# A change to a kernel

A Trainium2 kernel in raw Bass. Each change is traced through the code before it is run; then its result is given, and at the end why.

## The inputs

From the reference program:

~~~python
kernel_name = 'mk_flamingo_gated_d2_seqx_r4_6a84ba'
~~~

The reference program's inputs, by name, type and shape:

~~~text
x: float32 [16, 128, 256]
ctx_1024: float32 [16, 128, 256]
mask_BxSxS2_ff1: float32 [16, 128, 128]
g_xattn: float32 [2]
g_ffn: float32 [2]
L0_xattn_igate_w: float32 [8, 768]
L0_xattn_igate_b: float32 [8]
L0_xattn_fgate_w: float32 [8, 768]
L0_xattn_fgate_b: float32 [8]
L0_xattn_ln_scale: float32 [256]
L0_ffn_router_w: float32 [8, 256]
L0_ffn_expert_bias: float32 [8]
L0_ffn_w1: float32 [8, 512, 256]
L0_ffn_w3: float32 [8, 512, 256]
L0_ffn_w2: float32 [8, 256, 512]
L0_ffn_sw1: float32 [2, 512, 256]
L0_ffn_sw3: float32 [2, 512, 256]
L0_ffn_sw2: float32 [2, 256, 512]
L1_xattn_Wq: float32 [256, 256]
L1_xattn_bq: float32 [256]
L1_xattn_Wk: float32 [256, 256]
L1_xattn_bk: float32 [256]
L1_xattn_Wv: float32 [256, 256]
L1_xattn_bv: float32 [256]
L1_ffn_router_w: float32 [16, 256]
L1_ffn_correction_bias: float32 [16]
L1_ffn_gate_w: float32 [16, 256, 64]
L1_ffn_up_w: float32 [16, 256, 64]
L1_ffn_down_w: float32 [16, 64, 256]
L1_ffn_shared_gate_w: float32 [512, 256]
L1_ffn_shared_up_w: float32 [512, 256]
L1_ffn_shared_down_w: float32 [256, 512]
~~~

## The kernel

This version passes the check below. Parts that the changes do not touch are left out, as marked.

~~~python
from contextlib import ExitStack
import math
import numpy as np
import concourse.bass as bass
from concourse import mybir
F32 = mybir.dt.float32
F32R = mybir.dt.float32r
U32 = mybir.dt.uint32
I32 = mybir.dt.int32
ALU = mybir.AluOpType
ACT = mybir.ActivationFunctionType
AX = mybir.AxisListType
ds = bass.ds
B, S, D = 16, 128, 256
KT = D // 128
T = B * S
CH = 4
NCH = B // CH
NH0, DH0 = 8, 32
NH1, DH1 = 16, 16
HID = 512
HT = HID // 128
E0, NSH0 = 8, 2
# ... lines 24 to 30 left out
CELL_EPS = 1e-6
ROOT0 = math.sqrt(DH0)
BIG = 1e30
# ... lines 34 to 40 stand in the diff
for _name, _n in (("ID", 128), ("PEN", 128), ("BD0", 4), ("PAR", 2), ("REV", 16), ("EPS", 1), ("LNR", 1), ("ONE", 1),
                  ("TRI", 128), ("ONES", 128), ("KEEP", 128), ("STEP", B), ("TILE", NT)):
    C[_name] = _cols
    _cols += _n
C_ID, C_PEN, C_BD0, C_PAR, C_REV, C_EPS, C_LNR, C_ONE, C_TRI, C_ONES, C_KEEP, C_STEP, C_TILE = C.values()
C_END = _cols
def front(nc, X, XNT, ctxT_all, val, cst, small, loads, wg, bg, xn, AT, ET, m_dram, v_loaded, expo0, mrow1, m_first):
    half = CH // 2
    with ExitStack() as ctx:
        sb = lambda n, s, d=F32: ctx.enter_context(nc.sbuf_tensor("g_" + n, s, d))
        numbers = []
        def sem(n):
            handle = ctx.enter_context(nc.semaphore("g_" + n))
            numbers.append(handle.num)
            return handle
        pb = lambda n: ctx.enter_context(nc.psum_tensor("g_" + n, [128, 512], F32))
# ... lines 57 to 64 left out
        turned = [[pb(f"tp{p}{k}") for k in range(KT)] for p in range(2)]
        gate_ps, tok_ps, row_ps, back_ps = pb("gate_ps"), pb("tok_ps"), pb("row_ps"), pb("back_ps")
        x_loaded, ctx_loaded = [sem(f"x_loaded{c}") for c in range(NCH)], sem("ctx_loaded")
        cst_loaded, w_loaded, small_loaded = sem("cst_loaded"), sem("w_loaded"), sem("small_loaded")
# ... lines 69 to 77 left out
        block = ctx.enter_context(nc.Block())
        @block.sync
        def _(sp):
            x, ctxT, ctx_dram, consts = loads
            part = lambda c: slice(c * CH, (c + 1) * CH)
            tokens = lambda c: slice(c * 512, (c + 1) * 512)
# ... lines 84 to 87 left out
            sp.dma_start(wg_sb[:], wg).then_inc(w_loaded, 16)
            sp.dma_start(bg_sb[:], bg).then_inc(w_loaded, 16)
            for c in range(NCH):
                sp.dma_start(ctxT_all[:, :, tokens(c)], ctxT[:, :, tokens(c)]).then_inc(ctx_loaded, 16)
            for dst, src in small:
                sp.dma_start(dst, src).then_inc(small_loaded, 16)
# ... lines 94 to 103 left out
        def _(pool):
            pool.wait_ge(w_loaded, 32)
# ... lines 106 to 248 left out
def cell(nc, X, XNT, ctxT_all, val, v_loaded, m_dram, cst, AT, ET, g_in, g_tanh, lns, ln_tanh, tiles, h, hmv, hstd,
# ... lines 250 to 252 left out
    PIECES = 8
    EARLY = 5
    with ExitStack() as ctx:
        sb = lambda n, s, d=F32: ctx.enter_context(nc.sbuf_tensor("c_" + n, s, d))
        sem = lambda n: ctx.enter_context(nc.semaphore("c_" + n))
        two = lambda f, n, *a: [f(f"{n}{p}", *a) for p in range(2)]
        one_col = sb("one_col", [128, KT, DH0])
        oT = two(sb, "oT", [128, KT + 1, 128])
# ... lines 261 to 263 left out
        score = ctx.enter_context(nc.psum_tensor("c_score", [128, 4 * 512], F32))
# ... lines 265 to 271 left out
        block = ctx.enter_context(nc.Block())
        def wait(eng, counter, value):
            if value > 0:
                eng.wait_ge(counter, value)
# ... lines 276 to 329 left out
        def _(pe):
# ... lines 331 to 341 left out
            def values(i):
                pe.wait_ge(cmat_ready, i + 1)
                for q in range(2):
                    s = 2 * i + q
                    if i == 0:
                        pe.wait_ge(v_loaded, 16)
                        pe.wait_ge(ones_ready, 1)
                    wait(pe, oT_ready, s - 1)
                    for k in range(KT):
                        for r in range(4):
                            n = 4 * k + r
                            pe.matmul(pvT[q][32 * r:32 * r + 32, k * 128:(k + 1) * 128], val[:, s, n * DH0:(n + 1) * DH0],
                                      cmat[i % 2][:, q, k, r], start=True, stop=True, skip_group_check=True)
                    for x in range(2):
                        for r in range(4):
                            n = 2 * r + x
                            last = pe.matmul(pvT[q][32 * r:32 * r + 32, KT * 128:(KT + 1) * 128], one_col[:, x],
                                             cmat[i % 2][:, q, n // 4, n % 4], start=(x == 0), stop=(x == 1),
                                             skip_group_check=True)
                    last.then_inc(pv_ready, 1)
            def turn_back(i):
                wait(pe, h_ready, i)
                for q in range(2):
                    pe.wait_ge(oT_ready, 2 * i + q + 1)
                    for k in range(KT + 1):
                        at = q * D + k * 128 if k < KT else 512 + q * 128
# ... lines 368 to 377 left out
        def _(act):
            act.activation(g_tanh[:], g_in[:], ACT.Tanh).then_inc(tanh_ready, 1)
            def keep_out(i):
                for q in range(2):
                    act.wait_ge(pv_ready, 2 * i + q + 1)
                    wait(act, back_ready, i)
                    act.copy(oT[q][:].rearrange("p k t -> p (k t)"), pvT[q][:, 0:(KT + 1) * 128]).then_inc(oT_ready, 1)
            for i in range(PAIRS):
                wait_expo(act, i)
                wait(act, cmat_ready, i - 1)
                for q in range(2):
                    for k in range(KT):
                        for r in range(4):
                            at = (2 * i + q) * NH0 + 4 * k + r
# ... lines 392 to 455 left out
def attention_tiles(nc):
    t = {}
    with ExitStack() as ctx:
        def sb(n, s, d=F32, on=ctx):
            t[n] = on.enter_context(nc.sbuf_tensor("a_" + n, s, d))
# ... lines 461 to 465 left out
        for n, shape in (("bq4", [128, KT]), ("bkm", [128, 2, KT]), ("bvt", [128, D]), ("nmx0", [128, 4, 4]), ("nmx1", [128, 4, 4]),
                         ("rs", [128, NH1]), ("stats2", [128, B, 6]), ("mean_var2", [128, B, 2]), ("std2", [128, B]),
                         ("rstd2", [128, B]), ("shift2", [128, B])):
# ... lines 469 to 478 left out
        sb("rw_raw", [128, KT * E1])
        sb("rw", [128, 2, KT, E1], F32R)
# ... lines 481 to 484 left out
        sb("eb", [128, E1])
# ... lines 486 to 490 left out
            sb(n, [128, CH, G1])
        sb("largest", [128, CH, 8])
# ... lines 493 to 515 stand in the diff
    U = NB1 * HT
    NU = NCH * U
    PREP0 = B - CH - 1
    with ExitStack() as ctx:
        sem = lambda n: sems.enter_context(nc.semaphore("a_" + n))
        pb = lambda n, k=1: ctx.enter_context(nc.psum_tensor("a_" + n, [128, 512 * k], F32))
        two = lambda f, n, *a: [f(f"{n}{p}", *a) for p in range(2)]
        pair = lambda n: [t[n + "0"], t[n + "1"]]
        XNT, hi, lo, w, bqk, bq4, bkm, bv, bvt, rs, picked = (
            t[n] for n in ("XNT", "hi", "lo", "w", "bqk", "bq4", "bkm", "bv", "bvt", "rs", "picked"))
        stats2, mean_var2, std2, rstd2, shift2 = (t[n] for n in ("stats2", "mean_var2", "std2", "rstd2", "shift2"))
        rw_raw, rw, stats, mean_var, std, rstd, shift, eb = (
# ... lines 528 to 534 left out
        prT, oT, xn = [t[f"prT{g}"] for g in range(4)], t["oT"], t["xn"]
        raw, cb, hhi, hlo = pair("raw"), pair("cb"), pair("hhi"), pair("hlo")
# ... lines 537 to 543 left out
        turned = two(pb, "turned")
# ... lines 545 to 552 left out
        gate = [score[:, 1024 * q:1024 * q + 512] for q in range(2)]
        up = [score[:, 1024 * q + 512:1024 * q + 1024] for q in range(2)]
        y_bank = [turned[0], turned[1], out_ps]
        raw_loaded, rw_loaded, split_done = two(sem, "raw_loaded"), sem("rw_loaded"), sem("split_done")
# ... lines 557 to 559 left out
        xn_turned, hi_ready, lo_ready = sem("xn_turned"), sem("hi_ready"), sem("lo_ready")
        logits_ready, sum_ready, sig_ready = sem("logits_ready"), sem("sum_ready"), sem("sig_ready")
        comb_ready, comb_turned, comb_kept, comb_stored = (sem("comb_ready"), sem("comb_turned"), sem("comb_kept"),
                                                           sem("comb_stored"))
        cb_loaded, cb_used = two(sem, "cb_loaded"), two(sem, "cb_used")
        gu_ready, gu_free, silu_ready = sem("gu_ready"), sem("gu_free"), sem("silu_ready")
        hid_ready, hhi_ready, hlo_ready = sem("hid_ready"), sem("hhi_ready"), sem("hlo_ready")
        h_used, y_free, stored = sem("h_used"), sem("y_free"), sem("stored")
# ... lines 568 to 580 left out
        nth = {part: n + 1 for n, part in enumerate(parts)}
# ... lines 582 to 594 left out
        def wait_bank(eng, part):
            at = lambda part_: bank_nth.get(part_, 7)
# ... lines 597 to 603 left out
        def wait(eng, counter, value):
            if value > 0:
                eng.wait_ge(counter, value)
# ... lines 607 to 615 left out
        def _(sp):
            for p in range(2):
                sp.wait_ge(y_stored[p], 16 * ((NT + 1 - p) // 2))
# ... lines 619 to 623 left out
            sp.dma_start(rw_raw[:], rw_dram.rearrange("p k e -> p (k e)")).then_inc(rw_loaded, 16)
            sp.dma_start(eb[:], eb_dram.rearrange("(o n) -> o n", o=1).broadcast_to([128, E1])).then_inc(rw_loaded, 16)
            sp.dma_start(raw[0][:], w1_dram[0]).then_inc(raw_loaded[0], 16)
            for c in range(2, NCH):
                p = c % 2
                sp.wait_ge(proj_ready, nth[(c - 2, "v", 1)])
# ... lines 630 to 757 left out
            def values(s, g):
                c, j = s // CH, s % CH
                if g == 0:
                    wait_kept(pe, (c, "v", j // 2))
                    wait(pe, o_ready, s)
                wait_prT(pe, s, g)
                for i in range(4):
                    head = 8 * (i // 2) + 2 * g + i % 2
                    last = pe.matmul(out_ps[32 * i:32 * i + 32, g * 128:(g + 1) * 128], v1[c % 2][:, j, head],
                                     prT[g][:, i], start=True, stop=True, skip_group_check=True)
                last.then_inc(pv_ready, 1)
# ... lines 769 to 1051 left out
        def _(dve):
# ... lines 1053 to 1236 left out
            def last_block_lo(third):
                dve.wait_ge(block_hi, 1 if third == 0 else 2)
                cols = slice(third * WN // 3, (third + 1) * WN // 3)
                dve.tensor_tensor(blocks[2][1][:, cols], raw[1][:, cols], blocks[2][0][:, cols].bitcast(F32), ALU.subtract
                                  ).then_inc(block_lo, 1)
            def hidden(u):
                c, n = u // U, u % U
                b, ht, q = n // HT, n % HT, u % 2
                if b == 0:
                    dve.wait_ge(silu_ready, u + 1)
                    dve.tensor_tensor(hid[q], act_g[q], up[q], ALU.mult).then_inc(gu_free, 1)
                else:
# ... lines 1249 to 1255 left out
                    dve.wait_ge(silu_ready, u + 1)
                    dve.tensor_tensor(hid[q], hid[q], act_g[q], ALU.mult).then_inc(gu_free, 1)
                dve.drain().then_inc(hid_ready, 1)
                dve.wait_ge(hhi_ready, u + 1)
                dve.tensor_tensor(hlo[q][:], hid[q], hhi[q][:].bitcast(F32), ALU.subtract).then_inc(hlo_ready, 1)
            def add_chunk(c):
                dve.wait_ge(h_used, (c + 1) * U)
                for j in range(CH):
# ... lines 1264 to 1266 left out
                    if j % 2 == 1:
                        last.then_inc(y_free, 1)
# ... lines 1269 to 1352 left out
def top1(dve, src, oh, mx, rev, shape):
# ... lines 1354 to 1359 left out
    dve.drain()
    dve.tensor_reduce(mx, oh, AX.X, ALU.max)
# ... lines 1362 to 1368 stand in the diff
    HALF = CH // 2
    LATE = (2, 3)
    with ExitStack() as ctx:
        sb = lambda n, s, d=F32: ctx.enter_context(nc.sbuf_tensor("f_" + n, s, d))
# ... lines 1373 to 1386 stand in the diff
        N = B * E0
        lg, oh0, oh1, l2 = (raw1[:, N * n:N * (n + 1)].rearrange("p (s b e) -> p s b e", s=B, b=1) for n in range(4))
        chosen, total, running, pos, over = (raw1[:, N * n:N * (n + 1)].rearrange("p (e s) -> p e s", e=E0) for n in range(4, 9))
        lgT = raw1[0:NCH * E0, WN - 512:WN]
        ended = raw1[0:1, N * 9:N * 9 + NT * E0].rearrange("p (i e) -> p i e", i=NT)
# ... lines 1392 to 1395 left out
        gate, up = two(pb, "gate"), two(pb, "up")
        y_bank = [pb(f"y{n}") for n in range(3)]
        choice = pb("choice")
        turned = [choice, y_bank[2]]
# ... lines 1400 to 1403 left out
        hi_ready, lo_ready = sem("hi_ready"), sem("lo_ready")
        logits_ready, logits_kept, logits_turned, logits_taken = (sem("logits_ready"), sem("logits_kept"), sem("logits_turned"),
# ... lines 1406 to 1408 left out
        choice_done = sem("choice_done")
        slots_ready, weights_ready = sem("slots_ready"), sem("weights_ready")
        scattered, scattered2 = two(sem, "scattered"), two(sem, "scattered2")
# ... lines 1412 to 1418 stand in the diff
        gate_cols = lambda k, ht: slice(k * HID + ht * 128, k * HID + (ht + 1) * 128)
        up_cols = lambda k, ht: slice((KT + k) * HID + ht * 128, (KT + k) * HID + (ht + 1) * 128)
        down_cols = lambda ht: slice(2 * KT * HID + ht * D, 2 * KT * HID + (ht + 1) * D)
# ... lines 1422 to 1441 stand in the diff
                pool.wait_ge(hn_ready, LATE.index(c) + 1)
                for s in range(c * CH, (c + 1) * CH):
                    last = pool.tensor_tensor(X[:, s, :], X[:, s, :], h[:, s, :], ALU.add)
                last.then_inc(added, 1)
            def homes(k, part):
                at = slice(part * B // 2, (part + 1) * B // 2)
                pool.tensor_copy(XN[:, at, D:D + 1].bitcast(I32), home[:, k, at].rearrange("p (s o) -> p s o", o=1))
                pool.tensor_copy(XN[:, at, D + 1:D + 2], slot_weight[:, at, k:k + 1])
            def scatter(k, s, done):
                pool.indirect_dma_start(xg_dram, bass.IndirectOffsetOnAxis(ap=slots[:, k, s:s + 1], axis=0),
                                        XN[:, s, :], None).then_inc(done, 16)
# ... lines 1453 to 1458 left out
            pool.wait_ge(slots_blank, 16)
# ... lines 1460 to 1471 left out
        def _(pe):
            def turn(c, half):
                pe.wait_ge(xn_dve, c + 1)
                pe.wait_ge(xn_act, c + 1)
                wait(pe, lo_ready, 2 * c)
                for k in range(KT):
                    for j in range(HALF):
                        at = k * 256 + j * 128
                        last = pe.transpose(turned[half][:, at:at + 128], XN[:, c * CH + half * HALF + j, k * 128:(k + 1) * 128],
                                            cst[:, C_ID:C_ID + 128])
# ... lines 1482 to 1492 stand in the diff
                pe.wait_ge(logits_kept, 1)
                for j in range(CH):
                    last = pe.transpose(choice[:, j * NCH * E0:(j + 1) * NCH * E0], lgT[:, j * 128:(j + 1) * 128],
                                        cst[0:NCH * E0, C_ID:C_ID + NCH * E0])
# ... lines 1497 to 1504 left out
            def gate_up(u):
                c, n = u // U, u % U
                b, ht, q = n // HT, n % HT, u % 2
                wait(pe, gu_free, u - 1)
                if n == 0:
                    pe.wait_ge(lo_ready, 2 * c + 2)
# ... lines 1511 to 1522 stand in the diff
                b, ht, q = n // HT, n % HT, u % 2
                whi, wlo = shared[b]
                for part, h_, ready in ((0, hhi, hhi_ready), (1, hlo, hlo_ready)):
                    pe.wait_ge(ready, u + 1)
                    for j in range(CH):
                        use = 2 * c + j // 2
                        if n == 0 and part == 0 and j % 2 == 0:
                            if use == 2:
                                pe.wait_ge(lo_ready, 2 * NCH)
                            wait(pe, y_free, use - 2)
# ... lines 1533 to 1537 left out
                last.then_inc(h_used, 1)
# ... lines 1539 to 1555 left out
        def _(act):
# ... lines 1557 to 1565 left out
            def normalise(c):
                act.wait_ge(shift_ready, c + 1)
                for s in range(c * CH + HALF, (c + 1) * CH):
                    last = act.activation(XN[:, s, 0:D], X[:, s, :], ACT.Identity, bias=shift[:, s:s + 1],
                                          scale=rstd[:, s:s + 1])
# ... lines 1571 to 1581 stand in the diff
                act.copy(hhi[u % 2][:], hid_of(u)).then_inc(hhi_ready, 1)
            def block1_hi(half):
# ... lines 1584 to 1589 stand in the diff
            normalise(0)
            keep_hi(0, 0)
            keep_hi(0, 1)
            block1_hi(1)
            deviation(1, 2)
# ... lines 1595 to 1600 stand in the diff
                    deviation(2, 4)
                elif u == 12:
                    act.wait_ge(diff_ready, 1)
# ... lines 1604 to 1611 left out
        def _(dve):
# ... lines 1613 to 1626 left out
            def normalise(c):
# ... lines 1628 to 1633 left out
                for s in range(c * CH, c * CH + HALF):
                    last = dve.scalar_tensor_tensor(XN[:, s, 0:D], X[:, s, :], mean_var[:, s, 0:1],
                                                    rstd[:, s:s + 1].broadcast_to([128, D]), ALU.subtract, ALU.mult)
# ... lines 1637 to 1645 stand in the diff
            flat = lambda a: a[:].rearrange("p s b e -> p (s b e)")
            cols = lambda a: a[:].rearrange("p e s -> p (e s)")
            def block1_lo(third):
                dve.wait_ge(block_hi, 1 if third == 0 else 2)
                cols = slice(third * WN // 3, (third + 1) * WN // 3)
                dve.tensor_tensor(shared[1][1][:, cols], raw1[:, cols], shared[1][0][:, cols].bitcast(F32), ALU.subtract
                                  ).then_inc(block_lo, 1)
            def logits():
                dve.wait_ge(logits_ready, 1)
                dve.tensor_scalar(lgT[:], choice[0:NCH * E0, :], eb[0:NCH * E0], None, ALU.add).then_inc(logits_kept, 1)
# ... lines 1656 to 1714 left out
            def experts_of_tiles():
# ... lines 1716 to 1723 left out
                dve.tensor_copy(tile_expert[:], expert_c[:]).then_inc(choice_done, 1)
# ... lines 1725 to 1731 left out
                dve.drain()
                dve.tensor_tensor(slot_weight[:, :, 1:2], slot_weight[:, :, 0:1], e2[:], ALU.mult).then_inc(weights_ready, 1)
# ... lines 1734 to 1740 stand in the diff
                dve.wait_ge(hhi_ready, u + 1)
                dve.scalar_tensor_tensor(hlo[q][:], hid_of(u), 1.0, hhi[q][:].bitcast(F32), ALU.mult, ALU.subtract).then_inc(hlo_ready, 1)
            def add_half(c, half):
                dve.wait_ge(h_used, (c + 1) * U)
                for j in range(half * HALF, (half + 1) * HALF):
                    last = dve.scalar_tensor_tensor(X[:, c * CH + j, :],
# ... lines 1747 to 1752 stand in the diff
            statistics(0)
            normalise(0)
# ... lines 1755 to 1758 left out
            for u in range(NU):
# ... lines 1760 to 1799 left out
                    positions()
                elif u == 13:
# ... lines 1802 to 1816 stand in the diff
        pb = lambda n: ctx.enter_context(nc.psum_tensor("t_" + n, [128, 512], F32))
# ... lines 1818 to 1833 stand in the diff
            if not isinstance(value, int) or value > 0:
                eng.wait_ge(counter, value)
        def over(eng, body):
            body(0, 0, 1)
            body(1, 1, 2 - 1)
            pairs = (NT - 5) // 2
# ... lines 1840 to 1844 left out
        inside = lambda i, n: not isinstance(i, int) or i < n
        @block.sync
        def _(sp):
            def load(i, p, nth):
                wait(sp, xt_ready, i - 1)
                wait(sp, dest_ready, i - 1)
                sp.dma_start(x[p][:], xg_dram[ds(i * 128, 128), :]).then_inc(x_loaded[p], 16)
                if isinstance(i, int) and i == NT - 1:
                    for dst, src, loaded in later:
                        sp.dma_start(dst, src).then_inc(loaded, 16)
            sp.wait_ge(h_used, LAST_FIRST_BLOCK)
            over(sp, load)
        @block.gpsimd
        def _(pool):
            def send(i, p, nth):
                pool.wait_ge(y_ready, i + 1)
                pool.sem_inc(sent, 1)
                pool.indirect_dma_start(y_dram, bass.IndirectOffsetOnAxis(ap=dest[p][:, 0:1].bitcast(U32), axis=0), y[p][:],
                                        None).then_inc(y_stored[p], 16)
            over(pool, send)
        @block.tensor
        def _(pe):
            def turn_x(i, p, nth):
                pe.wait_ge(x_loaded[p], nth * 16)
                wait(pe, xT_ready, i)
                for k in range(KT):
# ... lines 1871 to 1885 stand in the diff
                for h in range(HT):
                    last = pe.transpose(h_turned[:, h * 128:(h + 1) * 128], hid[p][:, h * 128:(h + 1) * 128],
                                        cst[:, C_ID:C_ID + 128])
                last.then_inc(ht_ready, 1)
            def down(i, p, e):
                if isinstance(i, int) and i == 0:
                    pe.wait_ge(y_free, 2 * NCH)
                pe.wait_ge(hidT_ready, i + 1)
                wait(pe, y_ready, i - 1)
                for h in range(HT):
                    at = 2 * KT * HID + h * D
                    last = pe.matmul(y_ps[p][:, 0:D], hidT[p][:, h], W[:, ds(e, 1), at:at + D],
                                     start=(h == 0), stop=(h == HT - 1))
                last.then_inc(down_ready, 1)
            expert = lambda i: pe.value_load(tile_expert[0:1, ds(i, 1)], min_val=0, max_val=E0 - 1)
            def body(i, p, nth):
# ... lines 1902 to 1938 stand in the diff
                dve.wait_ge(up_ready, i + 1)
                wait(dve, ht_ready, i - 1)
                dve.tensor_tensor(hid[p][:], act_g[p][:], up[p][:], ALU.mult).then_inc(hid_ready, 1)
                wait(dve, y_stored[p], (nth - 1) * 16)
# ... lines 1943 to 1950 left out
            dve.wait_ge(h_used, NSH0 * HT * NCH)
# ... lines 1952 to 1955 left out
def program(nc, x, ctx_in, ctxT, mask, consts, token_homes, blank_rows, g_xattn, g_ffn, wg, bg, ln_scale, rw0, eb0, w0,
            wqkv, bqk, bv, rw1, eb1, w1, out):
    m_dram = nc.dram_tensor("m_rows", (128, 128), F32, kind="Internal").ap()
    xg_dram = nc.dram_tensor("slot_tokens", (NT * 128, D + 2), F32, kind="Internal").ap()
    y_dram = nc.dram_tensor("outputs", (2 * T + NT * 128, D), F32, kind="Internal").ap()
    comb_dram = nc.dram_tensor("comb_rows", (NCH * E1 * CH, 128), F32, kind="Internal").ap()
    with ExitStack() as ctx:
        sb = lambda n, s, d=F32: ctx.enter_context(nc.sbuf_tensor(n, s, d))
        X = sb("X", [128, B, D])
        cst = sb("cst", [128, C_END])
        g_in = sb("g_in", [128, 4])
        g_tanh = sb("g_tanh", [128, 4])
        slots_blank, v_loaded = ctx.enter_context(nc.semaphore("p_slots_blank")), ctx.enter_context(nc.semaphore("p_v_loaded"))
        t = attention_tiles(nc)
        y_stored, k_loaded, m_loaded = ([ctx.enter_context(nc.semaphore(f"p_{n}{p}")) for p in range(2)]
                                        for n in ("y_stored", "k_loaded", "m_loaded"))
        w_loaded, ones_ready = (ctx.enter_context(nc.semaphore(n)) for n in ("p_w_loaded", "p_ones_ready"))
        later = [(t["w"][:], wqkv.rearrange("w p k n -> p w k n"), w_loaded), (t["bqk"][:], bqk, w_loaded),
# ... lines 1974 to 1977 left out
        with ExitStack() as ctx1:
            sb1 = lambda n, s, d=F32: ctx1.enter_context(nc.sbuf_tensor(n, s, d))
            W = sb1("W", [128, E0, WN])
            slots, slot_weight = sb1("slots", [128, 2, B], U32), sb1("slot_weight", [128, B, 2])
            tile_expert = sb1("tile_expert", [1, NT], I32)
# ... lines 1983 to 1989 stand in the diff
            raw = W[:, E0 - 1, :]
            with ExitStack() as ctx2:
# ... lines 1992 to 2001 stand in the diff
                    XNT, AT, ET = sb0("XNT0", [128, KT, T]), sb0("AT", [128, 128]), sb0("ET", [128, 128])
                    ctxT_all, val = sb0("ctxT_all", [128, KT, T]), sb0("val", [128, B, D])
                    row = lambda a, n: a.rearrange("(o n) -> o n", o=1).broadcast_to([128, n])
                    small = [(g_in[:, 0:2], row(g_xattn, 2)), (g_in[:, 2:4], row(g_ffn, 2)), (lns[:], row(ln_scale, D)),
                             (home[:], token_homes), (eb[:], eb0), (rw_raw[:], rw0.rearrange("p k e -> p (k e)"))]
                    dead = front(nc, X, XNT, ctxT_all, val, cst, small, (x, ctxT, ctx_in, consts), wg, bg, h, AT[:], ET[:],
                                 m_dram, v_loaded, cell_tiles[1][0], cell_tiles[0][1], m_first)
                    cell(nc, X, XNT, ctxT_all, val, v_loaded, m_dram, cst, AT, ET, g_in, g_tanh, lns, ln_tanh, cell_tiles,
# ... lines 2010 to 2028 stand in the diff
    c = np.zeros((128, C_END), np.float32)
    p = np.arange(128)
# ... lines 2031 to 2048 left out
def kernel(**inputs):
# ... lines 2050 to 2062 left out
    w0 = [ffn_block(a["L0_ffn_sw1"][i].T, a["L0_ffn_sw3"][i].T, a["L0_ffn_sw2"][i].T) for i in range(NSH0)]
# ... lines 2064 to 2071 left out
    bqk = _np.stack([a["L1_xattn_" + n].reshape(KT, 128).T for n in ("bq", "bk")], axis=1)
# ... lines 2073 to 2094 left out
~~~

## The check

Each version is built for the chip and then run in the instruction-level simulator with its race detector on. The run must end, and the outputs must be finite and agree with the reference within bounds. A version can fail by a data race, a semaphore race, a deadlock, NaN or inf, wrong values, a read of memory that it has not written, or a refusal by the build. The simulator fills memory that was never written with NaN and refuses most reads of bytes that still belong to an earlier tile. The race detector takes semaphore waits and drains, with what follows from them, as order. Queue order serves between TensorE's matmuls and transposes, except in the row-tile case below; on another engine it does not order a compute instruction's write after an earlier compute instruction's read, whatever the distance. It also counts as data races, when nothing orders them, two engines on one PSUM bank and 32-partition quadrant, reads included; two matmuls from different row tiles of one tiling mode into one bank and quadrant; and two Pool instructions in which different Q7 cores both read or both write the same 16 partitions, the cores being counted from each operand's start partition. A wait on an engine's compute instruction covers its earlier compute instructions. Most reads of SBUF or PSUM bytes last written under another tensor's name are refused, padding included.

## Change 1, to the kernel above

~~~diff
--- before.py
+++ after.py
@@ -34,7 +34,8 @@
 WN = 6 * HID
 RW = (2 * NCH - 1) * E0
 DOWN_COLS = 4 * HID
-LATE_COLS = 3 * HID
+LATE_COLS = WN - HID
+BELOW_MIDDLE = 8456
 LAST_FIRST_BLOCK = NSH0 * HT * NCH - HT
 NT = 2 * T // 128 + E0 - 1
 _cols, C = 0, {}
@@ -493,23 +494,27 @@
         sb("one", [128, CH, 1])
         sb("one2", [128, CH, 1])
         with ExitStack() as room:
-            for n, shape in (("kbd1", [128, KT, 2, CH, 128]), ("qT0", [128, KT, CH, 128]), ("qT1", [128, KT, CH, 128]),
-                             ("kbd0", [128, KT, 2, CH, 128]), ("keyT1", [128, KT, CH, 128]), ("keyT0", [128, KT, CH, 128]),
-                             ("v10", [128, CH, NH1, 32]), ("v11", [128, CH, NH1, 32]), ("sc0", [128, 4, 4, 128]),
-                             ("sc1", [128, 4, 4, 128]), ("pen0", [128, CH, 128]), ("pen1", [128, CH, 128]),
-                             ("pr0", [128, 4, 4, 128]), ("pr1", [128, 4, 4, 128]), ("w", [128, 3, KT, D]), ("prT3", [128, 4, 128]),
-                             ("oT", [128, 4, 128]), ("o_sb0", [128, D]), ("o_sb1", [128, D]), ("bv", [128, D]), ("bqk", [128, 2, KT])):
+            for n, shape in (("kbd1", [128, KT, 2, CH, 128]), ("qT1", [128, KT, CH, 128]), ("qT0", [128, KT, CH, 128]),
+                             ("kbd0", [128, KT, 2, CH, 128]), ("sc0", [128, 4, 4, 128]), ("sc1", [128, 4, 4, 128]),
+                             ("pr0", [128, 4, 4, 128]), ("pr1", [128, 4, 4, 128]), ("prT3", [128, 4, 128]),
+                             ("oT", [128, 4, 128]), ("o_sb0", [128, D]), ("o_sb1", [128, D]),
+                             ("keyT1", [128, KT, CH, 128]), ("keyT0", [128, KT, CH, 128]),
+                             ("v10", [128, CH, NH1, 32]), ("v11", [128, CH, NH1, 32]), ("pen0", [128, CH, 128]),
+                             ("pen1", [128, CH, 128]), ("w", [128, 3, KT, D]), ("bv", [128, D]), ("bqk", [128, 2, KT])):
                 sb(n, shape, F32, room)
         for n in ("hhi0", "hhi1", "hlo0", "hlo1"):
             sb(n, [128, 512], F32R)
-        for n in ("act_g0", "act_g1", "hid0", "hid1"):
+        for n in ("act_g0", "act_g1"):
             sb(n, [128, 512])
         sb("raw1", [128, WN])
+        sb("block2hi", [128, WN], F32R)
+        sb("block2lo", [128, WN], F32R)
+        sb("between", [128, 2048 + 4 * 512 + 512])
         sb("xn", [128, CH, D])
         sb("cb0", [128, HT, 512])
         sb("cb1", [128, HT, 512])
-        sb("block2hi", [128, WN], F32R)
-        sb("block2lo", [128, WN], F32R)
+        for n in ("hid0", "hid1"):
+            sb(n, [128, 512])
     return t
 def attention_feed_forward(nc, block, sems, X, t, ctxT_dram, mask_dram, cst, tanh_col, rw_dram, eb_dram, w1_dram, comb_dram, out, tanh1_col,
                            y_dram, y_stored, w_loaded, k_loaded, m_loaded, ones_ready):
@@ -1362,7 +1367,7 @@
     dve.drain()
     dve.tensor_tensor(oh, oh, bc(mx), ALU.is_equal)
     dve.drain()
-def shared_feed_forward(nc, block, sems, X, XN, plain, W, w_dram, under_tokens, raw1, raw1_loaded, shared, rw, eb, h, hstd, cst, home, slots_blank,
+def shared_feed_forward(nc, block, sems, X, XN, plain, W, W_hi, x_halves, w_dram, under_tokens, raw1, raw1_loaded, shared, rw, eb, h, hstd, cst, home, slots_blank,
                         xg_dram, slots, slot_weight, tile_expert, tanh_col):
     U = NSH0 * HT
     NU = NCH * U
@@ -1373,14 +1378,11 @@
         sem = lambda n: sems.enter_context(nc.semaphore("f_" + n))
         pb = lambda n: ctx.enter_context(nc.psum_tensor("f_" + n, [128, 512], F32))
         two = lambda f, n, *a: [f(f"{n}{p}", *a) for p in range(2)]
-        with nc.sbuf_tensor("f_plain2", [128, 3 * 512], F32) as plain2:
-            pass
-        xhi, xlo = sb("xhi", [128, KT, T], F32R), sb("xlo", [128, KT, T], F32R)
         hhi, hlo = two(sb, "hhi", [128, 512], F32R), two(sb, "hlo", [128, 512], F32R)
         hid1 = sb("hid1", [128, 512])[:]
-        plain2 = [plain2[:, 512 * n:512 * (n + 1)] for n in range(3)]
-        act_of = lambda u: (plain2 if u >= NU - U else plain)[u % 2]
-        hid_of = lambda u: hid1 if u % 2 else (plain2 if u >= NU - U else plain)[2]
+        hid_of = lambda u: hid1 if u % 2 else plain[u >= NU - U]
+        SPLIT = {16: 3, 17: 4, 18: 5, 25: 6, 26: 7, 28: 2, 29: 0, 30: 1}
+        nth_split = {e: n + 1 for n, e in enumerate(SPLIT.values())}
         hrstd = sb("hrstd", [128, B])
         stats, mean_var = sb("stats", [128, B, 6]), sb("mean_var", [128, B, 2])
         std, rstd, shift = (sb(n, [128, B]) for n in ("std", "rstd", "shift"))
@@ -1412,7 +1414,8 @@
         gu_ready, gu_free, silu_ready = sem("gu_ready"), sem("gu_free"), sem("silu_ready")
         hid_ready, hhi_ready, hlo_ready = sem("hid_ready"), sem("hhi_ready"), sem("hlo_ready")
         h_used, y_free = sem("h_used"), sem("y_free")
-        w_loaded = sem("w_loaded")
+        w_loaded, late_loaded = [sem(f"w_loaded{e}") for e in range(E0)], sem("late_loaded")
+        whi_ready, wlo_ready = sem("whi_ready"), sem("wlo_ready")
         def wait(eng, counter, value):
             if value > 0:
                 eng.wait_ge(counter, value)
@@ -1422,20 +1425,20 @@
         @block.sync
         def _(sp):
             for e in range(under_tokens, 5):
-                sp.dma_start(W[:, e, :], w_dram[NSH0 + e]).then_inc(w_loaded, 16)
+                sp.dma_start(W[:, e, :], w_dram[NSH0 + e]).then_inc(w_loaded[e], 16)
             sp.wait_ge(added, 2)
             sp.wait_ge(s2_done, 2)
             for e in (5, 6):
-                sp.dma_start(W[:, e, :], w_dram[NSH0 + e]).then_inc(w_loaded, 16)
+                sp.dma_start(W[:, e, :], w_dram[NSH0 + e]).then_inc(w_loaded[e], 16)
             sp.wait_ge(choice_done, 1)
-            sp.dma_start(W[:, 7, :], w_dram[NSH0 + 7]).then_inc(w_loaded, 16)
+            sp.dma_start(W[:, 7, :], w_dram[NSH0 + 7]).then_inc(w_loaded[7], 16)
             for p in range(2):
                 sp.wait_ge(scattered[p], 16 * B // 2)
                 sp.wait_ge(scattered2[p], 16 * B // 2)
-            sp.dma_start(W[:, 0, :], w_dram[NSH0]).then_inc(w_loaded, 16)
-            sp.dma_start(W[:, 1, 0:LATE_COLS], w_dram[NSH0 + 1, :, 0:LATE_COLS]).then_inc(w_loaded, 16)
+            sp.dma_start(W[:, 0, :], w_dram[NSH0]).then_inc(w_loaded[0], 16)
+            sp.dma_start(W[:, 1, 0:LATE_COLS], w_dram[NSH0 + 1, :, 0:LATE_COLS]).then_inc(w_loaded[1], 16)
             sp.wait_ge(hlo_ready, NU - U)
-            sp.dma_start(W[:, 1, LATE_COLS:WN], w_dram[NSH0 + 1, :, LATE_COLS:WN]).then_inc(w_loaded, 16)
+            sp.dma_start(W[:, 1, LATE_COLS:WN], w_dram[NSH0 + 1, :, LATE_COLS:WN]).then_inc(late_loaded, 16)
         @block.gpsimd
         def _(pool):
             def add(c):
@@ -1482,11 +1485,11 @@
                 last.then_inc(xn_turned, 1)
             def router():
                 pe.wait_ge(lo_ready, 2 * NCH)
-                passes = [(w_, x_, k) for k in range(KT) for w_, x_ in ((0, xhi), (0, xlo), (1, xhi))]
+                passes = [(w_, x_, k) for k in range(KT) for w_, x_ in ((0, 0), (0, 1), (1, 0))]
                 for m, (w_, x_, k) in enumerate(passes):
                     for c in range(NCH):
                         last = pe.matmul(choice[0:NCH * E0, :], rw[:, w_, k, (NCH - 1 - c) * E0:(2 * NCH - 1 - c) * E0],
-                                         x_[:, k, c * 512:(c + 1) * 512], start=(m == 0 and c == 0),
+                                         x_halves[:, c, x_, k], start=(m == 0 and c == 0),
                                          stop=(m == len(passes) - 1 and c == NCH - 1))
                 last.then_inc(logits_ready, 1)
             def turn_logits():
@@ -1511,12 +1514,12 @@
                 if u == HT:
                     pe.wait_ge(block_lo, 3)
                 whi, wlo = shared[b]
-                tokens = slice(c * 512, (c + 1) * 512)
+                xhi, xlo = (x_halves[:, c, half] for half in range(2))
                 for dst, cols in ((gate, gate_cols), (up, up_cols)):
                     for k in range(KT):
-                        pe.matmul(dst[q][:], whi[:, cols(k, ht)], xhi[:, k, tokens], start=(k == 0), stop=False)
-                        pe.matmul(dst[q][:], whi[:, cols(k, ht)], xlo[:, k, tokens], start=False, stop=False)
-                        last = pe.matmul(dst[q][:], wlo[:, cols(k, ht)], xhi[:, k, tokens], start=False, stop=(k == KT - 1))
+                        pe.matmul(dst[q][:], whi[:, cols(k, ht)], xhi[:, k], start=(k == 0), stop=False)
+                        pe.matmul(dst[q][:], whi[:, cols(k, ht)], xlo[:, k], start=False, stop=False)
+                        last = pe.matmul(dst[q][:], wlo[:, cols(k, ht)], xhi[:, k], start=False, stop=(k == KT - 1))
                 last.then_inc(gu_ready, 1)
             def down(u):
                 c, n = u // U, u % U
@@ -1571,11 +1574,10 @@
                 last.then_inc(xn_act, 1)
             def keep_hi(c, half):
                 act.wait_ge(xn_turned, 2 * c + half + 1)
-                at = c * 512 + half * 256
-                act.copy(xhi[:, :, at:at + 256], turned[half][:].rearrange("p (k t) -> p k t", k=KT)).then_inc(hi_ready, 1)
+                act.copy(x_halves[:, c, 0, :, half * 256:(half + 1) * 256], turned[half][:].rearrange("p (k t) -> p k t", k=KT)).then_inc(hi_ready, 1)
             def silu(u):
                 act.wait_ge(gu_ready, u + 1)
-                act.activation(act_of(u), gate[u % 2][:], ACT.Silu).then_inc(silu_ready, 1)
+                act.activation(hid_of(u), gate[u % 2][:], ACT.Silu).then_inc(silu_ready, 1)
             def keep_hhi(u):
                 act.wait_ge(hid_ready, u + 1)
                 wait(act, h_used, u - 1)
@@ -1584,6 +1586,14 @@
                 act.wait_ge(raw1_loaded, 16)
                 cols = slice(half * WN // 2, (half + 1) * WN // 2)
                 act.copy(shared[1][0][:, cols], raw1[:, cols]).then_inc(block_hi, 1)
+            def split_hi(u):
+                e = SPLIT[u]
+                act.wait_ge(w_loaded[e], 16)
+                if e < 3:
+                    act.wait_ge(h_used, LAST_FIRST_BLOCK)
+                elif e == 3:
+                    act.wait_ge(logits_ready, 1)
+                act.copy(W_hi[:, e], W[:, e, 0:KT * HID]).then_inc(whi_ready, 1)
             unscale(LATE[0])
             block1_hi(0)
             deviation(0, 1)
@@ -1595,6 +1605,8 @@
             for u in range(NU):
                 silu(u)
                 keep_hhi(u)
+                if u in SPLIT:
+                    split_hi(u)
                 if u == 0:
                     unscale(LATE[1])
                 elif u == 3:
@@ -1637,9 +1649,9 @@
                 last.then_inc(xn_dve, 1)
             def keep_lo(c, half):
                 dve.wait_ge(hi_ready, 2 * c + half + 1)
-                at = c * 512 + half * 256
-                dve.tensor_tensor(xlo[:, :, at:at + 256], turned[half][:].rearrange("p (k t) -> p k t", k=KT),
-                                  xhi[:, :, at:at + 256].bitcast(F32), ALU.subtract).then_inc(lo_ready, 1)
+                at = slice(half * 256, (half + 1) * 256)
+                dve.tensor_tensor(x_halves[:, c, 1, :, at], turned[half][:].rearrange("p (k t) -> p k t", k=KT),
+                                  x_halves[:, c, 0, :, at].bitcast(F32), ALU.subtract).then_inc(lo_ready, 1)
             shape = [128, B, 1, E0]
             rev = cst[:, C_REV:C_REV + E0].rearrange("p (a b e) -> p a b e", a=1, b=1).broadcast_to(shape)
             spread = lambda a: a[:].rearrange("p g (k o) -> p g k o", o=1).broadcast_to(shape)
@@ -1734,7 +1746,7 @@
             def hidden(u):
                 q = u % 2
                 dve.wait_ge(silu_ready, u + 1)
-                dve.tensor_tensor(hid_of(u), act_of(u), up[q][:], ALU.mult).then_inc(gu_free, 1)
+                dve.tensor_tensor(hid_of(u), hid_of(u), up[q][:], ALU.mult).then_inc(gu_free, 1)
                 dve.drain().then_inc(hid_ready, 1)
             def low(u):
                 q = u % 2
@@ -1747,6 +1759,11 @@
                                                     y_bank[(2 * c + half) % 3][:, (j % 2) * D:(j % 2 + 1) * D],
                                                     tanh_col, X[:, c * CH + j, :], ALU.mult, ALU.add)
                 last.then_inc(y_free, 1)
+            def split_lo(u):
+                e = SPLIT[u]
+                dve.wait_ge(whi_ready, nth_split[e])
+                gates = W[:, e, 0:KT * HID]
+                dve.tensor_tensor(gates.bitcast(F32R), gates, W_hi[:, e].bitcast(F32), ALU.subtract).then_inc(wlo_ready, 1)
             dve.reciprocal(hrstd[:], hstd[:])
             dve.drain().then_inc(hrstd_ready, 1)
             add_h(0)
@@ -1802,15 +1819,17 @@
                     slot_weights()
                 elif u == 14:
                     experts_of_tiles()
+                elif u in SPLIT:
+                    split_lo(u)
         def add_last(dve):
             for j in range(CH):
                 last = dve.scalar_tensor_tensor(X[:, (NCH - 1) * CH + j, :],
                                                 y_bank[(2 * NCH - 2 + j // 2) % 3][:, (j % 2) * D:(j % 2 + 1) * D],
                                                 tanh_col, X[:, (NCH - 1) * CH + j, :], ALU.mult, ALU.add)
             last.then_inc(y_free, 2)
-        return add_last, w_loaded, choice_done, h_used, y_free
-def routed_tiles(nc, block, sems, W, xg_dram, y_dram, tile_expert, cst, y_stored, later, before):
-    add_last, w_loaded, choice_done, h_used, y_free = before
+        return add_last, late_loaded, wlo_ready, choice_done, h_used, y_free
+def routed_tiles(nc, block, sems, W, W_hi, xg_dram, y_dram, tile_expert, cst, y_stored, later, before):
+    add_last, late_loaded, wlo_ready, choice_done, h_used, y_free = before
     with ExitStack() as ctx:
         sb = lambda n, s, d=F32: ctx.enter_context(nc.sbuf_tensor("t_" + n, s, d))
         sem = lambda n: sems.enter_context(nc.semaphore("t_" + n))
@@ -1818,16 +1837,19 @@
         two = lambda f, n, *a: [f(f"{n}{p}", *a) for p in range(2)]
         x = two(sb, "x", [128, D + 2])
         next_dest, dest = two(sb, "next_dest", [128, 2], I32), two(sb, "dest", [128, 2], I32)
+        y = two(sb, "y", [128, D])
         xT = two(sb, "xT", [128, KT, 128])
-        y = two(sb, "y", [128, D])
+        xT_hi, xT_lo = two(sb, "xT_hi", [128, KT, 128], F32R), two(sb, "xT_lo", [128, KT, 128], F32R)
+        hidT = two(sb, "hidT", [128, HT, 128])
+        sb("under", [128, BELOW_MIDDLE])
         act_g = two(sb, "act_g", [128, HID])
         hid = two(sb, "hid", [128, HID])
-        hidT = two(sb, "hidT", [128, HT, 128])
         gate, up, y_ps = two(pb, "gate"), two(pb, "up"), two(pb, "y_ps")
         x_turned, h_turned = pb("x_turned"), pb("h_turned")
         x_loaded = two(sem, "x_loaded")
         xt_ready, xT_ready, gate_ready, up_ready = sem("xt_ready"), sem("xT_ready"), sem("gate_ready"), sem("up_ready")
         silu_ready, hid_ready, ht_ready, hidT_ready = sem("silu_ready"), sem("hid_ready"), sem("ht_ready"), sem("hidT_ready")
+        xhi_ready = sem("xhi_ready")
         down_ready, y_ready = sem("down_ready"), sem("y_ready")
         dest_ready, sent = sem("dest_ready"), sem("sent")
         def wait(eng, counter, value):
@@ -1871,15 +1893,21 @@
                     last = pe.transpose(x_turned[:, k * 128:(k + 1) * 128], x[p][:, k * 128:(k + 1) * 128],
                                         cst[:, C_ID:C_ID + 128])
                 last.then_inc(xt_ready, 1)
-            def product(i, p, out, part, ready, e):
-                if part == 0:
-                    pe.wait_ge(xT_ready, i + 1)
+            def gates(i, p, e):
+                pe.wait_ge(xT_ready, i + 1)
                 wait(pe, hid_ready, i - 1)
                 for k in range(KT):
-                    at = (part * KT + k) * HID
-                    last = pe.matmul(out[p][:], xT[p][:, k], W[:, ds(e, 1), at:at + HID],
-                                     start=(k == 0), stop=(k == KT - 1))
-                last.then_inc(ready, 1)
+                    cols = slice(k * HID, (k + 1) * HID)
+                    pe.matmul(gate[p][:], xT_hi[p][:, k], W_hi[:, ds(e, 1), cols], start=(k == 0), stop=False)
+                    pe.matmul(gate[p][:], xT_hi[p][:, k], W[:, ds(e, 1), cols].bitcast(F32R), start=False, stop=False)
+                    last = pe.matmul(gate[p][:], xT_lo[p][:, k], W_hi[:, ds(e, 1), cols], start=False, stop=(k == KT - 1))
+                last.then_inc(gate_ready, 1)
+            def ups(i, p, e):
+                wait(pe, hid_ready, i - 1)
+                for k in range(KT):
+                    at = (KT + k) * HID
+                    last = pe.matmul(up[p][:], xT[p][:, k], W[:, ds(e, 1), at:at + HID], start=(k == 0), stop=(k == KT - 1))
+                last.then_inc(up_ready, 1)
             def turn_hidden(i, p):
                 pe.wait_ge(hid_ready, i + 1)
                 wait(pe, hidT_ready, i)
@@ -1902,37 +1930,47 @@
                 e = expert(i)
                 if inside(i, NT - 1):
                     e_next = expert(i + 1)
-                    product(i + 1, 1 - p, gate, 0, gate_ready, e_next)
+                    gates(i + 1, 1 - p, e_next)
+                if inside(i, NT - 2):
+                    turn_x(i + 2, p, nth + 1)
                 turn_hidden(i, p)
                 if inside(i, NT - 1):
-                    product(i + 1, 1 - p, up, 1, up_ready, e_next)
-                if inside(i, NT - 2):
-                    turn_x(i + 2, p, nth + 1)
+                    ups(i + 1, 1 - p, e_next)
                 down(i, p, e)
             turn_x(0, 0, 1)
             pe.wait_ge(choice_done, 1)
-            pe.wait_ge(w_loaded, 16 * (E0 + 1))
+            pe.wait_ge(late_loaded, 16)
+            pe.wait_ge(wlo_ready, E0)
             e0 = expert(0)
-            product(0, 0, gate, 0, gate_ready, e0)
-            product(0, 0, up, 1, up_ready, e0)
+            gates(0, 0, e0)
             turn_x(1, 1, 1)
+            ups(0, 0, e0)
             over(pe, body)
         @block.scalar
         def _(act):
+            def keep_xhi(i, p):
+                act.wait_ge(xt_ready, i + 1)
+                act.copy(xT_hi[p][:].rearrange("p k t -> p (k t)"), x_turned[:, 0:D]).then_inc(xhi_ready, 1)
             def body(i, p, nth):
                 act.wait_ge(gate_ready, i + 1)
                 wait(act, hid_ready, i - 1)
                 act.activation(act_g[p][:], gate[p][:], ACT.Silu).then_inc(silu_ready, 1)
+                if inside(i, NT - 2):
+                    keep_xhi(i + 2, p)
                 act.wait_ge(ht_ready, i + 1)
                 wait(act, down_ready, i - 1)
                 act.copy(hidT[p][:].rearrange("p h t -> p (h t)"), h_turned[:]).then_inc(hidT_ready, 1)
+            keep_xhi(0, 0)
+            keep_xhi(1, 1)
             over(act, body)
         @block.vector
         def _(dve):
             def keep_x(i, p):
-                dve.wait_ge(xt_ready, i + 1)
+                dve.wait_ge(xhi_ready, i + 1)
                 wait(dve, up_ready, i - 1)
-                dve.tensor_copy(xT[p][:].rearrange("p k t -> p (k t)"), x_turned[:, 0:D]).then_inc(xT_ready, 1)
+                dve.tensor_copy(xT[p][:].rearrange("p k t -> p (k t)"), x_turned[:, 0:D])
+                dve.tensor_tensor(xT_lo[p][:].rearrange("p k t -> p (k t)"), x_turned[:, 0:D],
+                                  xT_hi[p][:].rearrange("p k t -> p (k t)").bitcast(F32), ALU.subtract).then_inc(xT_ready, 1)
                 dve.tensor_copy(next_dest[p][:], x[p][:, D:D + 2].bitcast(I32)).then_inc(dest_ready, 1)
             def body(i, p, nth):
                 dve.wait_ge(silu_ready, i + 1)
@@ -1983,7 +2021,7 @@
             room = W[:].rearrange("p e n -> p (e n)")
             under_tokens = 2
             XN = room[:, 0:B * (D + 2)].rearrange("p (s d) -> p s d", s=B)
-            plain = [W[:, 1, LATE_COLS + 512 * n:LATE_COLS + 512 * (n + 1)] for n in range(3)]
+            plain = W[:, 1, LATE_COLS:WN]
             cell_tiles = [[room[:, 4096 * n + 2048 * p:4096 * n + 2048 * (p + 1)]
                            .rearrange("p (q k r t) -> p q k r t", q=2, k=KT, r=4) for p in range(2)] for n in range(4)]
             h = room[:, 16384:16384 + B * D].rearrange("p (s d) -> p s d", s=B)
@@ -1992,10 +2030,15 @@
                 sb2 = lambda n, s, d=F32: ctx2.enter_context(nc.sbuf_tensor(n, s, d))
                 home, hmv, eb = sb2("home", [128, 2, B], I32), sb2("hmv", [128, B, 2]), sb2("eb0", [128, 1])
                 hstd = sb2("hstd", [128, B])
+                rw = sb2("rw0_halves", [128, 2, KT, RW], F32R)
+                with ExitStack() as place:
+                    place.enter_context(nc.sbuf_tensor("under_whi", [128, WN + HID], F32))
+                    whi = place.enter_context(nc.sbuf_tensor("whi", [128, E0, KT * HID], F32R))
+                    plain2 = place.enter_context(nc.sbuf_tensor("plain2", [128, 512], F32))[:]
                 m_first, raw1_loaded = (ctx2.enter_context(nc.semaphore(n)) for n in ("p_m_first", "p_raw1_loaded"))
                 halves_of = lambda n: [sb2(n + half, [128, WN], F32R) for half in ("hi", "lo")]
                 sw0 = halves_of("sw0")
-                rw_raw, rw = room[:, 20480:20480 + KT * RW], sb2("rw0_halves", [128, 2, KT, RW], F32R)
+                rw_raw = room[:, 20480:20480 + KT * RW]
                 with ExitStack() as ctx0:
                     sb0 = lambda n, s, d=F32: ctx0.enter_context(nc.sbuf_tensor(n, s, d))
                     lns, ln_tanh = sb0("lns", [128, D]), sb0("ln_tanh", [128, D])
@@ -2010,19 +2053,20 @@
                          h, hmv, hstd, raw, w0[0], w0[1], sw0, rw_raw[:], rw, blank_rows, xg_dram, slots_blank, m_first,
                          raw1_loaded, dead)
                 block = ctx.enter_context(nc.Block(no_gpsimd_drain=True))
-                before = shared_feed_forward(nc, block, ctx, X, XN, plain, W, w0, under_tokens, raw, raw1_loaded,
+                x_halves = sb2("x_halves", [128, NCH, 2, KT, 512], F32R)
+                before = shared_feed_forward(nc, block, ctx, X, XN, (plain, plain2), W, whi, x_halves, w0, under_tokens, raw, raw1_loaded,
                                              [sw0, halves_of("sw1")], rw, eb, h, hstd, cst, home, slots_blank, xg_dram, slots,
                                              slot_weight, tile_expert, g_tanh[:, 2:3])
             @block.gpsimd
             def _(pool):
-                pool.wait_ge(before[3], NSH0 * HT * NCH)
+                pool.wait_ge(before[4], NSH0 * HT * NCH)
                 for p in range(2):
                     pool.memset(t[f"v1{p}"][:], 0.0)
                 pool.drain()
                 for p in range(2):
                     pool.memset(t[f"v1{p}"][:, :, :, DH1:DH1 + 1], 1.0)
                 pool.drain().then_inc(ones_ready, 1)
-            routed_tiles(nc, block, ctx, W, xg_dram, y_dram, tile_expert, cst, y_stored, later, before)
+            routed_tiles(nc, block, ctx, W, whi, xg_dram, y_dram, tile_expert, cst, y_stored, later, before)
         attention_feed_forward(nc, block, ctx, X, t, ctxT, mask, cst, g_tanh[:, 1:2], rw1, eb1, w1, comb_dram, out,
                                g_tanh[:, 3:4], y_dram, y_stored, w_loaded, k_loaded, m_loaded, ones_ready)
 def constants():
~~~

### Trace

1. The diff, hunk by hunk.
 - Constants: `LATE_COLS` goes from 1536 to 2560; `BELOW_MIDDLE = 8456` is new.
 - `attention_tiles`: the `room` tensors are reordered, the tensors over them are reordered, and `between` is added.
 - `shared_feed_forward`: `xhi`/`xlo` become `x_halves`; `act_of` goes; `hid_of` uses `plain[0/1]`; `SPLIT`, per-expert `w_loaded[e]`, `late_loaded`, `whi_ready` and `wlo_ready` are added.
 - SP: loads are re-counted. PE: router and gate_up read `x_halves`. ACT: `silu` writes `hid_of`, and `split_hi` is new. DVE: in-place `hidden`, and `split_lo`.
 - `routed_tiles`: `xT_hi`, `xT_lo`, `under`, `xhi_ready`; `product` becomes `gates` (three F32R passes) and `ups`; `turn_x(i+2)` moves earlier.
 - `program`: `rw` moves before `sw0`; `whi` and `plain2` are overlays; `before[3]` becomes `before[4]`.

2. Addresses, in fp32 columns. Q is the end of `g_tanh`. `W` takes 24576, slots and slot_weight 64, tile_expert 40 with padding, so ctx2 starts at R = Q+24680. home 32, hmv 32, eb 8, hstd 16, rw 224 give S = R+312. sw0 is S..S+6144, x_halves S+6144..S+14336, sw1 up to S+20480. Overlays: whi is S+3584..S+11776, plain2 S+11776..S+12288. The total equals the old sw0+sw1+xhi+xlo, so space does not grow.

3. Do routed tensors hit live `whi` (R+3896..R+12088)? x 528, next_dest and dest 32, y 512, xT 512, xT_hi 512, xT_lo 512, hidT 1024: the end is R+3632, below whi. `under` 8456 reaches exactly R+12088, then act_g and hid end at R+14136. `under` is never written. Closed.

4. Does a `W_hi` write hit live data? whi[e] starts at S+3584+1024e. e=0 and 1 lie in sw0lo; e=2 in sw0lo and x chunk 0; e=3 chunk 0; e=4 chunks 0 and 1; e=5 chunk 1; e=6 chunks 1 and 2; e=7 chunk 2; plain2 chunk 2.
 - u=16, e=3: ACT has passed `gu_ready` 17, so gate_up(0..15) are done. The router reads every chunk, and `act.wait_ge(logits_ready, 1)` covers it. The router waits `lo_ready` 8, which orders all keep_hi and keep_lo.
 - u=17, 18 (e=4, 5): chunks 0 and 1 are finished.
 - u=25, 26 (e=6, 7): `gu_ready` 26 means gate_up(23) is done. silu(24) writes plain2 after `gu_ready` 25.
 - u=28, 29, 30 (e=2, 0, 1): `h_used` 28 is down(27), the last use of sw0 on the PE. Closed.

5. Can those waits hang? down(27) needs hhi and hlo of u=27, produced before ACT reaches split_hi(28). Loads: e=2, 3, 4 at once; 5 and 6 after `added` and `s2_done`; 7 after `choice_done` (u=14); 0 and 1 after the scatters. None needs a later ACT step. SPLIT has all eight experts; nth_split follows dict order, which is ACT's order. split_lo(u) follows hidden(u), so ACT can reach split_hi(u). The visible elif chain ends at 13 and 14; earlier arms are left out.

6. Does silu(u) overwrite `hid_of(u-2)` under its readers? keep_hhi(u-2) and low(u-2) read it. silu(u) follows keep_hhi(u-1), which waits `hid_ready` u, set by a drain after hidden(u-1). If the loop runs hidden then low, that drain follows low(u-2), and low(u-2) waited for keep_hhi(u-2). The loop's first lines are left out; the definitions show that order but the calls are unseen. With hidden(u-1) before low(u-2) that drain would not cover low(u-2), and this argument would not hold.

7. W1: plain is columns 2560:3072. The 0:2560 load is disjoint, and XN ends at room column 4128, before 5632. The late load waits `hlo_ready` 24, so low(22) is past. split_hi(30) reads only columns 0:1024.

8. PE waits `late_loaded` 16 and `wlo_ready` 8. The latter follows `whi_ready`, which follows each `w_loaded[e]`, so up and down columns are covered too. split_lo works in place elementwise, after ACT's read. Its output is F32R, and gates reads W bitcast to F32R, both operands F32R. A question remains whether the builder objects that DMA also wrote those bytes as F32; the deliberate F32R output supplies the rounding. The Trainium skill does not say.

9. x_turned bank. ACT copies after `xt_ready` i+1; DVE reads only after `xhi_ready` i+1; PE overwrites for i+1 after `xT_ready` i+1, which sits on DVE's last read. So ACT and DVE never meet on the bank, the case the Trainium skill's PSUM page calls a collision. xT_hi[p] is rewritten after turn_x(i), queued after gates(i-2); xT_lo[p] after `up_ready` i-1, meaning ups(i-2). Closed.

10. Routed order. Start: turn_x(0), gates(0) needs keep_x(0); turn_x(1) waits `xT_ready` 1; ups(0). ACT's preamble supplies hi 0 and 1. body(0): gates(1) waits `xT_ready` 2, turn_x(2) the same, then turn_hidden(0). ACT: silu(0), keep_xhi(2), hidT(0). load(2) waits `xt_ready` 1 and `dest_ready` 1. Even if DVE runs keep_x(1) after hid(0), silu(0) precedes it. Middle i=20: turn_x(22) needs keep_x(21), whose ACT half waits for turn_x(21) in body(19). Last, NT=39: the dynamic pairs cover 2..35, the tail is 36, 37, 38; turn_x and keep_xhi both stop at `inside(i, NT-2)`. Counts match.

11. Attention room, base Z. The old routed tensors ended at R+4656 = Q+29336, and old keyT1 (Z+6144) was presumably loaded while they lived, so Z is at least Q+23192. New keyT1 is Z+15872, at least Q+39064, above Q+38816. v10 and v11 start at Z+17920, above whi and routed tiles; with Z at that bound they lie in sw1, dead at `h_used` 32. `before[4]` is indeed h_used in the new tuple. The room total is the same.

12. y now lies near the start of qT1. Q projections follow the combine of y_dram rows, which needs `y_stored`. kbd1 already covered `dest`, read by that same indirect DMA. kbd0 covers hidT and some of whi[0]; it formerly covered hid and hidT, whose last PE read, down, follows all gates. Closed as far as printed.

13. Tensors over the room: raw1 now covers qT0 and kbd0, both read by chunk 2 scores, so the swap suits an early load. cb0/cb1 still cover v10/v11, and xn keyT0. hid covers the pens. block2lo's middle third now covers pr0's first half, where pens were; its last third covered pr0 before. The call sites are left out; the first third already needs sc1 to be dead.

14. Weighing: no certain fault is found. The riskiest new access is ACT's `W_hi[:, 3]` copy over x_halves, closed by the `logits_ready` wait. Left over are unseen call orders for low and last_block_lo, which could give a race, and the F32R rule for W. The forecast is a pass.

Verdict before the run: it passes the check (chance of passing: 80 in 100).

### Result

The version passed the check. It also gave the right result on a Trainium2 chip.

## Why change 1 passed

A near version failed with a data race:

~~~text
RaceCondition: Single-core race (core 0)
READ(sw1lo) without proper synchronization with prior op WRITE(whi) which is Activation instruction #241, but this READ is only synchronized with Activation instructions through #240.
Prior Instruction I-2561 : ACT TensorCopy wait:S[f_w_loaded5]>=16 out=[dt.float32r@whi_set+5120:[[8192, 128], [1, 1024]]] in=[dt.float32@W_set+15360:[[24576, 128], [1, 1024]]]  update:S[f_whi_ready]++1
[cut]
~~~

From that version to this one:

~~~diff
--- before.py
+++ after.py
@@ -1368,5 +1368,5 @@
     dve.tensor_tensor(oh, oh, bc(mx), ALU.is_equal)
     dve.drain()
-def shared_feed_forward(nc, block, sems, X, XN, plain, W, W_hi, w_dram, under_tokens, raw1, raw1_loaded, shared, rw, eb, h, hstd, cst, home, slots_blank,
+def shared_feed_forward(nc, block, sems, X, XN, plain, W, W_hi, x_halves, w_dram, under_tokens, raw1, raw1_loaded, shared, rw, eb, h, hstd, cst, home, slots_blank,
                         xg_dram, slots, slot_weight, tile_expert, tanh_col):
     U = NSH0 * HT
@@ -1379,5 +1379,4 @@
         pb = lambda n: ctx.enter_context(nc.psum_tensor("f_" + n, [128, 512], F32))
         two = lambda f, n, *a: [f(f"{n}{p}", *a) for p in range(2)]
-        x_halves = sb("x_halves", [128, NCH, 2, KT, 512], F32R)
         hhi, hlo = two(sb, "hhi", [128, 512], F32R), two(sb, "hlo", [128, 512], F32R)
         hid1 = sb("hid1", [128, 512])[:]
@@ -1968,8 +1967,7 @@
         def _(dve):
             def keep_x(i, p):
-                dve.wait_ge(xt_ready, i + 1)
+                dve.wait_ge(xhi_ready, i + 1)
                 wait(dve, up_ready, i - 1)
                 dve.tensor_copy(xT[p][:].rearrange("p k t -> p (k t)"), x_turned[:, 0:D])
-                dve.wait_ge(xhi_ready, i + 1)
                 dve.tensor_tensor(xT_lo[p][:].rearrange("p k t -> p (k t)"), x_turned[:, 0:D],
                                   xT_hi[p][:].rearrange("p k t -> p (k t)").bitcast(F32), ALU.subtract).then_inc(xT_ready, 1)
@@ -2056,5 +2054,6 @@
                          raw1_loaded, dead)
                 block = ctx.enter_context(nc.Block(no_gpsimd_drain=True))
-                before = shared_feed_forward(nc, block, ctx, X, XN, (plain, plain2), W, whi, w0, under_tokens, raw, raw1_loaded,
+                x_halves = sb2("x_halves", [128, NCH, 2, KT, 512], F32R)
+                before = shared_feed_forward(nc, block, ctx, X, XN, (plain, plain2), W, whi, x_halves, w0, under_tokens, raw, raw1_loaded,
                                              [sw0, halves_of("sw1")], rw, eb, h, hstd, cst, home, slots_blank, xg_dram, slots,
                                              slot_weight, tile_expert, g_tanh[:, 2:3])
~~~

The narrow place is `act.copy(W_hi[:, e], ...)`, which writes an overlay at S+3584..S+11776, where S is the start of `sw0`. `x_halves` is allocated before the argument `halves_of("sw1")` is evaluated, so it takes S+6144..S+14336 and `sw1` starts at S+14336. `whi` and `plain2` (to S+12288) therefore reach only `sw0`'s low half and chunks 0 to 2 of `x_halves`. Those are spent by the time of each write, through `gu_ready`, `act.wait_ge(logits_ready, 1)` and `act.wait_ge(h_used, LAST_FIRST_BLOCK)`.

The near version allocated `x_halves` inside `shared_feed_forward`, after `sw1`. `sw1hi` was then S+6144..S+9216 and `sw1lo` S+9216..S+12288. The message's write, `whi_set+5120`, is expert 5 at S+8704..S+9728, and its last 512 columns are `sw1lo`. That copy runs at u=18, while block 1 of chunk 2 (u=20 to 23) and of chunk 3 (u=28 to 31) has still to read `sw1`. The cut message does not show the reading instruction; it is likely a `gate_up` matmul on `wlo`. In the passing version the same write falls in chunk 1, last used at u=15 and by the router.

The diff also changes `keep_x`: `dve.wait_ge(xhi_ready, i + 1)` now stands before the `tensor_copy`, so the Vector read of `x_turned` no longer may overlap the Scalar read of the same bank. The shown message does not report that pair, and moving this wait does not touch the fault on `sw1lo`.

The deciding rule is in the message: a read needs synchronisation with the earlier write of the same bytes. The addresses come from the code.

The trace in hindsight. The forecast was right. Steps 2 and 4 decided it: the address list puts `sw1` above `whi`, and each expert's copy is matched to a dead region and a wait. Recounted, the bases, the 3632, 12088 and 14136 offsets, the waits of 28 and 24 and NT=39 hold. Step 6 rested on the left-out call order of `hidden` and `low`; step 11 on a guessed base for the room; steps 12 and 13 on left-out call sites. The result settles these doubts for this build, and step 8's question whether `W`, written by DMA and then bitcast to F32R, is accepted. The chip run showed a right result, not the absence of every race.

To carry over. When a tensor is overlaid on others by allocation order, work out the address of every tensor under it, including those allocated as call arguments, and check that each one's last reader is waited for before the overlay's write.
